# A change to a kernel

A Trainium2 kernel in raw Bass. Each change is traced through the code before it is run; then its result is given, and at the end why.

## The inputs

The reference program's inputs, by name, type and shape:

~~~text
x: float32 [2, 256, 128]
ctx_1024: float32 [2, 512, 128]
L0_attn_w_qkv: float32 [16, 3, 128, 64]
L0_attn_w_o: float32 [1024, 128]
L0_xattn_sim_alpha: float32 [1]
L0_xattn_sim_beta: float32 [1]
L0_ffn_W1: float32 [8, 128, 512]
L0_ffn_b1: float32 [8, 512]
L0_ffn_W2: float32 [8, 512, 128]
L0_ffn_b2: float32 [8, 128]
L0_ffn_Wr: float32 [128, 8]
L0_ffn_br: float32 [8]
~~~

## The kernel

This version passes the check below. Parts that the changes do not touch are left out, as marked.

~~~python
from contextlib import ExitStack
import concourse.bass as bass
from concourse import mybir
F32 = mybir.dt.float32
F32R = mybir.dt.float32r
U32 = mybir.dt.uint32
ALU = mybir.AluOpType
ACT = mybir.ActivationFunctionType
AX_X = mybir.AxisListType.X
P = 128
EPS = 1e-5
def decoder_layer(nc, x, ctx, w_qkv, w_o, sim_alpha, sim_beta, W1, b1, W2, b2, Wr, br, out):
    B, S, D = x.shape
    H, _, _, N = w_qkv.shape
    K = ctx.shape[1]
    E, _, HID = W1.shape
    T = B * S
    TT = T // P
    QT = S // P
    KT = K // P
    PAIRS = H // 2
    STEPS = B * PAIRS
    UNITS = 2 * STEPS
# ... lines 24 to 30 stand in the diff
    PLAIN = 2
    SPLIT = range(FIRST_SPLIT, NE - PLAIN)
    SCALE = float(N) ** -0.5
    assert D == P and N == 64 and S == 256 and B == 2 and K == 512 and HID == 512 and HC == 4
    with ExitStack() as stack:
        def sb(name, shape, dt=F32):
            return stack.enter_context(nc.sbuf_tensor(name, shape, dt))
        def sem(name):
            return stack.enter_context(nc.semaphore(name))
        ident = sb("ident", [P, P])
        ones = sb("ones", [P, 2])
        iota_k = sb("iota_k", [P, K])
        half = sb("half", [P, QT])
        xr = sb("xr", [P, TT, D])
        ctx_sb = sb("ctx_sb", [P, B * KT, D])
        ctx_hi = sb("ctx_hi", [P, B, K], F32R)
        ctx_lo = sb("ctx_lo", [P, B, K], F32R)
        wo = sb("wo", [P, PAIRS, D])
        ab = sb("ab", [P, 2])
        nab = sb("nab", [P, 4])
        with nc.sbuf_tensor("w1raw", [P, NW, HID], F32) as w1raw:
            pass
        w2lo_first = sb("w2lo_first", [P, NW, HC, D], F32R)
        w2hi = sb("w2hi", [P, E - PLAIN, HC, D], F32R)
# ... lines 55 to 63 stand in the diff
        mv = sb("mv", [P, 3, TT, 2])
        vare = sb("vare", [P, 3, TT])
        rstd = sb("rstd", [P, 3, TT])
        xn = sb("xn", [P, TT, D])
        xaT = sb("xaT", [P, T])
        xnT = sb("xnT", [P, T])
        xThi = sb("xThi", [P, T], F32R)
        xTlo = sb("xTlo", [P, T], F32R)
        v = sb("v", [P, TT, H * N])
        nmax = sb("nmax", [P, UNITS, QT])
        den = sb("den", [P, UNITS, QT])
        rden = sb("rden", [P, UNITS, QT])
        probsT = sb("probsT", [P, NPT, QT, S])
        oT = sb("oT", [P, STEPS, S])
        sims = sb("sims", [P, QT, K])
        expn = sb("expn", [P, QT, K])
        thT = sb("thT", [P, KT, S])
# ... lines 81 to 85 left out
        xm = sb("xm", [P, QT, D + 2])
        cnt1 = sb("cnt1", [P, B, KT])
        rcnt = sb("rcnt", [P, B, KT])
        outk = sb("outk", [P, KT, D])
# ... lines 90 to 100 left out
        wgt = sb("wgt", [P, TT, E])
        wgtT = sb("wgtT", [E, T])
        hid = sb("hid", [P, NHID, 2, S])
        with nc.sbuf_tensor("wqkv", [P, 3, H * N], F32) as wqkv, nc.sbuf_tensor("qk", [P, NQK, 2 * S], F32) as qk,                 nc.sbuf_tensor("probs", [P, NP, QT, S], F32) as probs:
            pass
        w2lo = sb("w2lo", [P, 3, HC, D], F32R)
        hid_hi = sb("hid_hi", [P, 4, 2, S], F32R)
        hid_lo = sb("hid_lo", [P, 4, 2, S], F32R)
        warm = sims[:, 0, 0:P]
        def expert(n):
            return n if n < E else (n - E + PLAIN) % E
        EARLY = E - FIRST_SPLIT
        PARTS = [*range(FIRST_SPLIT, E), *range(PLAIN, FIRST_SPLIT)]
# ... lines 114 to 117 left out
        rows = nc.dram_tensor("rows", [B * E, S], F32, kind="Internal").ap()
        wide = probsT[:, :, :, :].rearrange("p n t s -> p (n t) s")
        term = sb("term", [P, 2, S])
        total = sb("total", [P, B, S])
        bank = [stack.enter_context(nc.psum_tensor(f"bank{n}", [P, 512], F32)) for n in range(8)]
        bank_proj, bank_o, bank_m = bank[5:8]
        bank_hidden = [bank[2], bank[0], bank[1], bank[3]]
        bank_expert = [bank_proj, bank_o]
        bank_split = [bank_proj, bank_o, bank_m]
        def split_bank(n):
            return bank_expert[n % 2] if n < E else bank_split[(n - E) % 3]
        FIVE_BANKS = 20
        bank_x = bank[4]
        bank_cross = [bank_m, bank_x]
        def v_bank(n):
            return bank_o if n in (1, 3) else bank_m
        bank_first = [bank_m, bank[3]]
        def proj_bank(s):
            return bank_x if s == 1 else bank_proj
        def unit_bank(u):
            return bank[u % 5] if u < FIVE_BANKS else bank[u % 4]
        def expert_bank(n, g):
            return bank_m if (n, g) == (NE - 1, 1) else bank_expert[n % 2]
        def norm_bank(m):
            return bank_x if NORMS[m][0] == 2 else bank_m
        ld_ctx, ld_wo, ld_ab, ld_small, ld_b1 = (sem(n) for n in ("ld_ctx", "ld_wo", "ld_ab", "ld_small", "ld_b1"))
        ld_first = [sem(f"ld_first{t}") for t in range(QT)]
        ld_second = sem("ld_second")
# ... lines 146 to 151 stand in the diff
        warm_ready = sem("warm_ready")
        ones_ready = sem("ones_ready")
        iota_ready = sem("iota_ready")
        const_ready = sem("const_ready")
        wq_scaled = sem("wq_scaled")
        ehi_ready = sem("ehi_ready")
        elo_ready = sem("elo_ready")
        step_done = sem("step_done")
        var_first = sem("var_first")
        rstd_first = sem("rstd_first")
        var_ready = sem("var_ready")
        rstd_ready = sem("rstd_ready")
        norm_ready = sem("norm_ready")
# ... lines 165 to 169 left out
        b1T_psum = sem("b1T_psum")
        b1_ready = sem("b1_ready")
# ... lines 172 to 195 left out
        tanh_ready = sem("tanh_ready")
        sim_ready = sem("sim_ready")
        simT_psum = sem("simT_psum")
        index_ready = sem("index_ready")
        mask_ready = sem("mask_ready")
        xm_ready = sem("xm_ready")
        agg_psum = sem("agg_psum")
        outk_ready = sem("outk_ready")
        xout_psum = sem("xout_psum")
        x2_ready = sem("x2_ready")
        logit_psum = sem("logit_psum")
        shift_ready = sem("shift_ready")
        lth_ready = sem("lth_ready")
# ... lines 209 to 216 stand in the diff
        hid_lo_ready = sem("hid_lo_ready")
        w2hi_ready = sem("w2hi_ready")
        w2lo_ready = sem("w2lo_ready")
        gathered = sem("gathered")
        wide_ready = [sem(f"wide_ready{n}") for n in range(3)]
        term_ready = sem("term_ready")
        term_added = sem("term_added")
        total_turned = sem("total_turned")
        total_added = sem("total_added")
        eo_psum = sem("eo_psum")
        summed = sem("summed")
        x_t = x.rearrange("b (t p) d -> p (b t) d", p=P)
        out_t = out.rearrange("b (t p) d -> p (b t) d", p=P)
        HALF = H * N // 2
        QUART = HALF // 2
        WPIECES = [(2, 0, HALF), (0, 0, QUART), (1, 0, QUART), (0, QUART, QUART), (1, QUART, QUART),
# ... lines 233 to 239 stand in the diff
        block = stack.enter_context(nc.Block())
        @block.sync
        def _(sp):
            def piece(n):
                a, first, count = WPIECES[n]
                sp.dma_start(wqkv[:, a, first:first + count].rearrange("p (h n) -> p h n", n=N),
                             w_qkv[first // N:(first + count) // N, a].rearrange("h d n -> d h n")).then_inc(ld_w[n], 16)
            def first_layer(e):
                if e >= NW:
                    sp.wait_ge(elo_ready, e - NW + 1)
                sp.dma_start(w1raw[:, e % NW], W1[e]).then_inc(ld_w1[e], 16)
            sp.dma_start(xr[:, 0], x_t[:, 0]).then_inc(ld_first[0], 16)
            for n in range(len(WPIECES)):
                piece(n)
            first_layer(0)
# ... lines 255 to 265 stand in the diff
                first_layer(e)
            for e in range(E):
                sp.dma_start(w2[:, e], W2[e].rearrange("(c p) d -> p c d", p=P)).then_inc(ld_w2[e], 16)
            def gather(b):
                sp.wait_ge(wgtT_ready, b + 1)
                sp.dma_start(rows[b * E:(b + 1) * E], wgtT[:, b * S:(b + 1) * S]).then_inc(gathered, 16)
                sp.wait_ge(gathered, 16 * (b + 1))
            def widen(k):
                b, e, count, at, taken = WIDE[k]
                if taken:
                    sp.wait_ge(term_ready, taken)
                sp.dma_start(wide[:, at:at + count], rows[b * E + e:b * E + e + count].partition_broadcast(P))\
                    .then_inc(wide_ready[k], 16)
# ... lines 279 to 283 left out
            for t in range(TT):
                if t < QT:
                    sp.wait_ge(total_added, 1)
                else:
                    sp.wait_ge(summed, SUMS + t % QT + 1)
                sp.dma_start(out_t[:, t], xr[:, t]).then_inc(stored, 16)
            sp.wait_ge(stored, 16 * TT)
        @block.gpsimd
        def _(pool):
            def scale_queries(m):
                n = QPIECES[m]
                _, first, count = WPIECES[n]
                pool.wait_ge(ld_w[n], 16)
                nc.gpsimd.tensor_scalar(wqkv[:, 0, first:first + count], wqkv[:, 0, first:first + count], SCALE, 1.0,
                                        ALU.mult, ALU.mult).then_inc(wq_scaled, 1)
# ... lines 299 to 314 left out
            def normalise(u):
                pool.wait_ge(rden_ready, u + 1)
                for t in range(QT):
                    last = nc.gpsimd.tensor_scalar(probs[:, u % NP, t], probs[:, u % NP, t], rden[:, u, t:t + 1], 1.0,
                                                   ALU.mult, ALU.mult)
                last.then_inc(probs_ready, 1)
            def offset_exponential(t):
                pool.wait_ge(expn_ready, t + 1)
                nc.gpsimd.tensor_scalar(expn[:, t % QT], expn[:, t % QT], -1.0, -1.0, ALU.mult, ALU.add)\
                    .then_inc(offset_ready, 1)
            def sigmoid(q):
# ... lines 326 to 328 left out
                nc.gpsimd.tensor_scalar(half_rows, half_rows, 0.5, 0.5, ALU.mult, ALU.add).then_inc(sim_ready, 1)
# ... lines 330 to 354 left out
            def add_term(n):
                m, b = SPLIT.index(n), n // E
                pool.wait_ge(term_ready, m + 1)
                if terms_added(m) and m != EARLY + 1:
                    pool.wait_ge(term_added, terms_added(m))
                nc.gpsimd.tensor_tensor(total[:, b], total[:, b], term[:, m % 2], ALU.add).then_inc(term_added, 1)
            def scale_and_offset():
                pool.wait_ge(ld_ab, 32)
                nc.gpsimd.tensor_scalar(nab[:, 0:2], ab[:, :], -1.0, None, ALU.mult)
                nc.gpsimd.tensor_scalar(nab[:, 2:4], ab[:, :], 0.5, None, ALU.mult).then_inc(const_ready, 1)
            nc.gpsimd.memset(ident[:, :], 0.0).then_inc(zeroed, 1)
# ... lines 366 to 368 left out
            nc.gpsimd.affine_select(out=ident[:, :], in_=ident[:, :], compare_op=ALU.not_equal, fill=1.0,
# ... lines 370 to 435 left out
        def _(act):
            act.dma_start(xr[:, 1], x_t[:, 1]).then_inc(ld_first[1], 16)
            act.wait_ge(ld_first[0], 16)
            act.dma_start(xr[:, QT:TT], x_t[:, QT:TT]).then_inc(ld_second, 16)
# ... lines 440 to 442 left out
            def copy_xaT(b):
                act.wait_ge(xT_psum, b)
                nc.scalar.activation(xaT[:, b * S:(b + 1) * S], bank_m[:, 0:S], ACT.Copy).then_inc(xaT_ready, 1)
# ... lines 446 to 449 left out
            def exponentials(u):
# ... lines 451 to 453 left out
                for t in range(QT):
                    last = nc.scalar.activation(probs[:, u % NP, t], unit_bank(u)[:, t * S:(t + 1) * S], ACT.Exp,
                                                bias=nmax[:, u, t:t + 1], accum_out=den[:, u, t:t + 1])
                last.then_inc(exp_ready, 1)
# ... lines 458 to 463 left out
            def copy_x2nT(b):
                act.wait_ge(xT_psum, (2, 4)[b])
                nc.scalar.activation(xThi[:, b * S:(b + 1) * S], bank_m[:, 0:S], ACT.Copy).then_inc(x2hi_ready, 1)
# ... lines 467 to 480 left out
            def copy_x3nT(b):
                act.wait_ge(xT_psum, (3, 5)[b])
                nc.scalar.activation(xnT[:, b * S:(b + 1) * S], bank_x[:, 0:S], ACT.Copy).then_inc(x3nT_ready, 1)
# ... lines 484 to 487 left out
            def gelu(p):
                if p == 0:
                    act.wait_ge(b1_ready, 1)
# ... lines 491 to 493 left out
                for i in range(2):
                    c = HC * expert(p // 2) + 2 * (p % 2) + i
                    last = nc.scalar.activation(hid[:, p % NHID, i], bank_hidden[p % 4][:, i * S:(i + 1) * S], ACT.Gelu,
                                                bias=b1s[:, c:c + 1])
                last.then_inc(h_ready, 1)
# ... lines 499 to 541 left out
        def _(pe):
# ... lines 543 to 550 left out
            def turn_first(t):
                pe.wait_ge(norm_ready, t + 1)
                nc.tensor.transpose(bank_first[t][:, 0:P], xn[:, t], ident[:, :]).then_inc(xT_first, 1)
            def turn_tiles(m, src):
# ... lines 555 to 559 left out
                for g in range(QT):
                    pe.wait_ge(norm_ready, m * QT + g + 1)
                    last = nc.tensor.transpose(norm_bank(m)[:, g * P:(g + 1) * P], src[:, b * QT + g], ident[:, :])
                last.then_inc(xT_psum, 1)
            def project_v(n):
# ... lines 565 to 575 left out
                elif n in (5, 6):
                    pe.wait_ge(ctxT_ready, n - 4)
                elif n == 7:
# ... lines 579 to 581 left out
            def project(s):
# ... lines 583 to 587 left out
                elif j < PAIRS // 2:
# ... lines 589 to 595 left out
                for a in range(2):
                    last = nc.tensor.matmul(proj_bank(s)[:, a * S:(a + 1) * S], wqkv[:, a, j * P:(j + 1) * P],
                                            xaT[:, b * S:(b + 1) * S], start=True, stop=True)
                last.then_inc(proj_psum, 1)
            def scores(s):
# ... lines 601 to 603 left out
                elif s >= 2:
                    pe.wait_ge(pT_ready, 2 * s - 3)
                for t in range(QT):
                    for hh in range(2):
                        u, r = 2 * s + hh, slice(hh * N, (hh + 1) * N)
                        last = nc.tensor.matmul(unit_bank(u)[:, t * S:(t + 1) * S], qk[r, s % NQK, t * P:(t + 1) * P],
                                                qk[r, s % NQK, S:2 * S], start=True, stop=True)
                        if t == QT - 1:
                            last.then_inc(scores_ready, 1)
            def turn(u):
                pe.wait_ge(probs_ready, u + 1)
                for c in range(QT):
                    for t in range(QT):
                        last = nc.tensor.transpose(unit_bank(u)[:, c * S + t * P:c * S + (t + 1) * P],
                                                   probs[:, u % NP, t, c * P:(c + 1) * P], ident[:, :])
                last.then_inc(pT_psum, 1)
            def attend(s):
# ... lines 621 to 626 left out
                for c in range(QT):
                    for hh in range(2):
                        h = 2 * j + hh
                        last = nc.tensor.matmul(bank_o[hh * N:(hh + 1) * N, s % 2 * S:(s % 2 + 1) * S], v[:, b * QT + c, h * N:(h + 1) * N],
                                                probsT[:, (2 * s + hh) % NPT, c], start=(c == 0), stop=(c == QT - 1))
                last.then_inc(av_done, 1)
            def project_out(b, first, count):
                if first == 0:
                    if b == 0:
                        pe.wait_ge(b1_ready, 1)
                        pe.wait_ge(ld_wo, 16)
                    else:
                        pe.wait_ge(x2_ready, b)
                for j in range(first, first + count):
                    s = b * PAIRS + j
                    pe.wait_ge(oT_ready, s + 1)
                    for g in range(QT):
                        last = nc.tensor.matmul(bank_m[:, g * P:(g + 1) * P], oT[:, s, g * P:(g + 1) * P], wo[:, j],
                                                start=(j == 0 and g == 0), stop=(j == PAIRS - 1), skip_group_check=True)
                if first + count == PAIRS:
                    last.then_inc(out_done, 1)
            def turn_context(b):
                pe.wait_ge(ld_ctx, 16)
                if b == 0:
                    values_copied(4)
                else:
                    values_copied(5)
                for c in range(KT):
# ... lines 655 to 669 stand in the diff
                nc.tensor.matmul(dst, xTlo[:, tok], ctx_hi[:, b], start=False, stop=True).then_inc(sim_psum, 1)
            def similarity_turned(q):
                b, c2 = q // 2, q % 2
                pe.wait_ge(sims_ready, QT * (b + 1))
                for i in range(2):
                    c = 2 * c2 + i
                    for g in range(QT):
                        last = nc.tensor.transpose(bank_cross[c2][:, i * S + g * P:i * S + (g + 1) * P],
                                                   sims[:, g, c * P:(c + 1) * P], ident[:, :])
                last.then_inc(simT_psum, 1)
            def aggregate(b):
                pe.wait_ge(xm_ready, QT * (b + 1))
                pe.wait_ge(mask_ready, QT * (b + 1))
                for c in range(KT):
                    c2, i = c // 2, c % 2
                    pe.wait_ge(tanh_ready, 2 * b + c2 + 1)
                    at = i * (D + 2)
                    for g in range(QT):
                        m = mask[:, g, c * P:(c + 1) * P]
                        last = nc.tensor.matmul(bank_cross[c2][:, at:at + D + 2], m, xm[:, g], start=(g == 0),
                                                stop=(g == QT - 1))
                    if i == 1:
                        last.then_inc(agg_psum, 1)
            def cross_out(b):
                for c in range(KT):
                    pe.wait_ge(outk_ready, 2 * b + c // 2 + 1)
                    pe.wait_ge(sim_ready, 2 * b + c // 2 + 1)
                    for g in range(QT):
                        last = nc.tensor.matmul(bank_m[:, g * P:(g + 1) * P], thT[:, c, g * P:(g + 1) * P], outk[:, c],
                                                start=(c == 0 and g == 0), stop=(c == KT - 1), skip_group_check=True)
# ... lines 700 to 706 stand in the diff
                                            start=True, stop=True)
                last.then_inc(logit_psum, 1)
            def turn_weights(b):
                pe.wait_ge(wgt_ready, b + 1)
# ... lines 711 to 723 stand in the diff
                    pe.wait_ge(x3_split, b + 1)
                if p < 4:
                    pe.wait_ge(pT_ready, UNITS)
                else:
                    pe.wait_ge(h_ready, p - 3)
                if b == 0:
                    pe.wait_ge(elo_ready, e + 1)
                tok = slice(b * S, (b + 1) * S)
                for i in range(2):
                    cols = slice((p % 2 * 2 + i) * P, (p % 2 * 2 + i + 1) * P)
                    dst = bank_hidden[p % 4][:, i * S:(i + 1) * S]
                    nc.tensor.matmul(dst, w1hi[:, e, cols], xThi[:, tok], start=True, stop=False)
                    nc.tensor.matmul(dst, w1hi[:, e, cols], xTlo[:, tok], start=False, stop=False)
                    last = nc.tensor.matmul(dst, w1lo[:, e, cols], xThi[:, tok], start=False, stop=True)
                last.then_inc(h_psum, 1)
            def expert_out_split(n):
                m, j = SPLIT.index(n), PARTS.index(expert(n))
                pe.wait_ge(w2lo_ready, j + 1)
                if n < FIRST_SPLIT + 2:
                    pe.wait_ge(summed, QT * (n - 1))
                elif n < E + 2:
                    pe.wait_ge(term_ready, m - 1)
                elif n == E + 2:
                    pe.wait_ge(x2_ready, B)
                else:
                    pe.wait_ge(term_ready, m - 2)
                for c in range(HC):
                    pe.wait_ge(hid_lo_ready, 2 * m + c // 2 + 1)
                    k = (2 * m + c // 2) % 4
                    dst = split_bank(n)[:, 0:S]
                    nc.tensor.matmul(dst, w2hi[:, j, c], hid_hi[:, k, c % 2], start=(c == 0), stop=False)
                    nc.tensor.matmul(dst, w2hi[:, j, c], hid_lo[:, k, c % 2], start=False, stop=False)
                    last = nc.tensor.matmul(dst, w2_rest(j)[:, c], hid_hi[:, k, c % 2], start=False, stop=(c == HC - 1))
# ... lines 757 to 765 stand in the diff
            def expert_out(n):
                b, e = n // E, expert(n)
                pe.wait_ge(h_ready, 2 * n + 2)
                if b == 0:
                    pe.wait_ge(ld_w2[e], 16)
                if n == 0:
                    pe.wait_ge(qk_ready, STEPS)
                elif n == 1:
                    pe.wait_ge(oT_ready, STEPS)
                elif n < SPLIT[0]:
                    pe.wait_ge(summed, QT * (n - 1))
                elif n == SPLIT[-1] + 1:
                    pe.wait_ge(term_ready, len(SPLIT) - 2)
                else:
                    pe.wait_ge(term_ready, len(SPLIT))
                if n == NE - 1:
                    pe.wait_ge(x2_ready, B)
                for g in range(QT):
                    for c in range(HC):
                        last = nc.tensor.matmul(expert_bank(n, g)[:, g * P:(g + 1) * P],
                                                hid[:, (2 * n + c // 2) % NHID, c % 2, g * P:(g + 1) * P], w2[:, e, c],
                                                start=(c == 0), stop=(c == HC - 1))
                    if n == NE - 1 or g == QT - 1:
                        last.then_inc(eo_psum, 1)
            pe.wait_ge(warm_ready, 1)
            keep_busy(10)
            pe.wait_ge(identity_ready, 1)
# ... lines 793 to 839 left out
                    similarity_turned(1)
            project_out(1, 0, 3)
            turn_tiles(3, xn)
            project_out(1, 3, 3)
            logits(0)
            attend(STEPS - 2)
            attend(STEPS - 1)
            hidden(0)
            project_out(1, 6, 2)
            hidden(1)
            hidden(2)
            hidden(3)
            for n in range(NE):
# ... lines 853 to 859 stand in the diff
                    turn_total(0)
                if n == NE - 1:
                    turn_total(1)
                if n in SPLIT:
                    expert_out_split(n)
                else:
                    expert_out(n)
                if n == 6:
                    logits(1)
                if n + 2 < NE:
                    hidden(2 * n + 4)
                if n == 0:
                    turn_tiles(4, xn)
                if n == 4:
                    cross_out(1)
                if n + 2 < NE:
                    hidden(2 * n + 5)
                if n == 5:
                    turn_tiles(5, xn)
                if n == 2:
                    similarity_turned(2)
                    similarity_turned(3)
                if n == 3:
# ... lines 883 to 890 stand in the diff
            step_of = {}
            def done(ins):
                steps[0] += 1
                ins.then_inc(step_done, 1)
                return steps[0]
            def after(step):
                dve.wait_ge(step_done, step)
            def layernorm_stats(m, src):
                n, b = NORMS[m]
                for t in range(b * QT, (b + 1) * QT):
                    s = done(nc.vector.bn_stats(stats[:, n, t], src[:, t]))
                after(s)
                for t in range(b * QT, (b + 1) * QT):
                    s = done(nc.vector.bn_aggr(mv[:, n, t], stats[:, n, t]))
                after(s)
                nc.vector.tensor_scalar(vare[:, n, b * QT:(b + 1) * QT], mv[:, n, b * QT:(b + 1) * QT, 1], EPS, None,
                                        ALU.add).then_inc(var_ready, 1)
            def first_stats(t):
                after(done(nc.vector.bn_stats(stats[:, 0, t], xr[:, t])))
                after(done(nc.vector.bn_aggr(mv[:, 0, t], stats[:, 0, t])))
                nc.vector.tensor_scalar(vare[:, 0, t:t + 1], mv[:, 0, t, 1:2], EPS, None, ALU.add).then_inc(var_first, 1)
            def first_apply(t):
                dve.wait_ge(rstd_first, t + 1)
                nc.vector.tensor_scalar(xn[:, t], xr[:, t], mv[:, 0, t, 0:1], rstd[:, 0, t:t + 1],
                                        ALU.subtract, ALU.mult).then_inc(norm_ready, 1)
            def layernorm_apply(m, src, dst):
                n, b = NORMS[m]
                dve.wait_ge(rstd_ready, m)
                for t in range(b * QT, (b + 1) * QT):
                    nc.vector.tensor_scalar(dst[:, t], src[:, t], mv[:, n, t, 0:1], rstd[:, n, t:t + 1],
                                            ALU.subtract, ALU.mult).then_inc(norm_ready, 1)
# ... lines 922 to 930 left out
            def row_max(u):
                dve.wait_ge(scores_ready, u + 1)
                nc.vector.tensor_reduce(nmax[:, u], unit_bank(u).rearrange("p (t s) -> p t s", s=S), AX_X, ALU.max,
# ... lines 934 to 940 left out
            def residual(b):
                dve.wait_ge(out_done, b + 1)
                g = slice(b * QT, (b + 1) * QT)
                nc.vector.tensor_tensor(xr[:, g], bank_m[:, 0:S].rearrange("p (t d) -> p t d", d=D), xr[:, g],
                                        ALU.add).then_inc(x1_ready, 1)
                dve.wait_ge(x1_ready, b + 1)
                layernorm_stats(2 + 2 * b, xr)
            def add_normalised(b):
                m = 2 + 2 * b
                g = slice(b * QT, (b + 1) * QT)
                dve.wait_ge(norm_ready, QT * (m + 1))
                step_of["normalised added", b] = done(nc.vector.tensor_tensor(xr[:, g], xr[:, g], xn[:, g], ALU.add))
# ... lines 953 to 958 left out
            def largest(t):
                dve.wait_ge(offset_ready, t + 1)
                step_of["largest", t] = done(nc.vector.max(top8[:, t], expn[:, t % QT]))
            def choose(t):
                after(step_of["largest", t])
                s = done(nc.vector.max_index(idx8[:, t], top8[:, t], expn[:, t % QT]))
                step_of["similarity", t] = done(nc.vector.reciprocal(smax[:, t:t + 1], top8[:, t, 0:1]))
                after(s)
                nc.vector.tensor_copy(idxf[:, t:t + 1], idx8[:, t, 0:1]).then_inc(index_ready, 1)
            def weight_token(t):
# ... lines 969 to 972 left out
                nc.vector.tensor_scalar(xm[:, g, 0:D], xn[:, t], smax[:, t:t + 1], -1.0, ALU.mult, ALU.mult)\
                    .then_inc(xm_ready, 1)
            def context_rows(b):
                if b:
                    dve.wait_ge(xout_psum, b)
                for c2 in range(2):
                    dve.wait_ge(agg_psum, 2 * b + c2 + 1)
                    rows = slice(2 * c2, 2 * c2 + 2)
                    sums = bank_cross[c2][:, 0:2 * (D + 2)].rearrange("p (c d) -> p c d", d=D + 2)
                    counted = done(nc.vector.tensor_scalar(cnt1[:, b, rows], sums[:, :, D], 1.0, None, ALU.add))
                    done(nc.vector.tensor_tensor(outk[:, rows], sums[:, :, 0:D],
                                                 ctx_sb[:, b * KT + 2 * c2:b * KT + 2 * c2 + 2], ALU.add))
                    after(counted)
                    after(done(nc.vector.reciprocal(rcnt[:, b, rows], cnt1[:, b, rows])))
                    nc.vector.tensor_tensor(outk[:, rows], outk[:, rows], rcnt[:, b, rows].unsqueeze(2).to_broadcast([P, 2, D]),
                                            ALU.mult).then_inc(outk_ready, 1)
            def cross_residual(b):
                g = slice(b * QT, (b + 1) * QT)
                dve.wait_ge(xout_psum, b + 1)
                after(step_of["normalised added", b])
                nc.vector.tensor_tensor(xr[:, g], bank_m[:, 0:S].rearrange("p (t d) -> p t d", d=D), xr[:, g],
                                        ALU.add).then_inc(x2_ready, 1)
                dve.wait_ge(x2_ready, b + 1)
                layernorm_stats(3 + 2 * b, xr)
            def rest_x2(b):
                tok = slice(b * S, (b + 1) * S)
                dve.wait_ge(x2hi_ready, b + 1)
                nc.vector.tensor_tensor(xTlo[:, tok], bank_m[:, 0:S], xThi[:, tok].bitcast(F32), ALU.subtract)\
                    .then_inc(x2_split, 1)
            def split_x3(b):
                tok = slice(b * S, (b + 1) * S)
                dve.wait_ge(x3nT_ready, b + 1)
                after(done(nc.vector.tensor_copy(xThi[:, tok], xnT[:, tok])))
                nc.vector.tensor_tensor(xTlo[:, tok], xnT[:, tok], xThi[:, tok].bitcast(F32), ALU.subtract)\
                    .then_inc(x3_split, 1)
# ... lines 1008 to 1014 stand in the diff
                    s = done(nc.vector.max(lg8[:, t], lg[:, t]))
                after(s)
                nc.vector.tensor_tensor(lsh[:, g], lg[:, g], lg8[:, g, 0:1].to_broadcast([P, QT, E]),
                                        ALU.subtract).then_inc(shift_ready, 1)
                step_of["kept experts", b] = done(nc.vector.tensor_tensor(keep[:, g], lg[:, g],
                                                                          lg8[:, g, 1:2].to_broadcast([P, QT, E]), ALU.is_ge))
            def router_weights(b):
                g = slice(b * QT, (b + 1) * QT)
                dve.wait_ge(lth_ready, b + 1)
                after(step_of["kept experts", b])
                after(done(nc.vector.tensor_scalar(lden[:, g], lth[:, g], -1.0, 1.0, ALU.mult, ALU.add)))
                after(done(nc.vector.reciprocal(lrec[:, g], lden[:, g])))
                after(done(nc.vector.scalar_tensor_tensor(out=lex[:, g], in0=lth[:, g], scalar=1.0, in1=lrec[:, g],
                                                          op0=ALU.add, op1=ALU.mult)))
                after(done(nc.vector.tensor_tensor(wun[:, g], lex[:, g], keep[:, g], ALU.mult)))
                after(done(nc.vector.tensor_reduce(wsum[:, g], wun[:, g], AX_X, ALU.add)))
                after(done(nc.vector.reciprocal(wrec[:, g], wsum[:, g])))
                nc.vector.tensor_tensor(wgt[:, g], wun[:, g], wrec[:, g].unsqueeze(2).to_broadcast([P, QT, E]),
                                        ALU.mult).then_inc(wgt_ready, 1)
            def copy_wgtT(b):
                dve.wait_ge(wgtT_psum, b + 1)
                nc.vector.tensor_copy(wgtT[:, b * S:(b + 1) * S], bank_x[0:E, 0:S]).then_inc(wgtT_ready, 1)
            def copy_context(b):
                dve.wait_ge(ctxT_psum, b + 1)
                after(done(nc.vector.tensor_copy(ctx_hi[:, b], bank_m[:, :])))
                nc.vector.tensor_tensor(ctx_lo[:, b], bank_m[:, :], ctx_hi[:, b].bitcast(F32), ALU.subtract)\
# ... lines 1041 to 1056 stand in the diff
                nc.vector.tensor_tensor(hid_lo[:, k % 4], hid[:, (2 * n + half) % NHID], hid_hi[:, k % 4].bitcast(F32),
                                        ALU.subtract).then_inc(hid_lo_ready, 1)
            def weight_split(n):
                m, b = SPLIT.index(n), n // E
                first = m in (0, EARLY)
                dve.wait_ge(eo_psum, n + 1)
                if m == 0:
                    dve.wait_ge(wide_ready[0], 16)
                elif m == EARLY:
                    dve.wait_ge(wide_ready[1], 16)
                elif m == E:
# ... lines 1068 to 1080 stand in the diff
            def weight_expert(n):
                b, e = n // E, expert(n)
# ... lines 1083 to 1090 stand in the diff
                    t = b * QT + g
                    if n == NE - 1 or g == 0:
# ... lines 1093 to 1100 stand in the diff
            nc.vector.memset(warm, 1.0).then_inc(warm_ready, 1)
            dve.wait_ge(const_ready, 2)
            nc.vector.tensor_copy(xm[:, :, D:D + 2],
                                  ones[:, :].unsqueeze(1).to_broadcast([P, QT, 2])).then_inc(ones_ready, 1)
            for t in range(QT):
                dve.wait_ge(ld_first[t], 16)
                first_stats(t)
            for t in range(QT):
                first_apply(t)
            dve.wait_ge(ld_second, 16)
            layernorm_stats(1, xr)
            copy_qk(0)
            copy_qk(1)
            for k in range(TWOS):
                s, u = 2 * k, 4 * k
                if k == 5:
                    layernorm_apply(2, xr, xn)
# ... lines 1118 to 1128 left out
                elif k < 6:
# ... lines 1130 to 1149 left out
                if k == 0:
                    layernorm_apply(1, xr, xn)
# ... lines 1152 to 1154 left out
                    copy_v(7)
                    copy_b1()
                if k == 5:
                    largest(0)
                    choose(0)
                    largest(1)
                    choose(1)
                if k == 6:
                    context_rows(0)
            cross_residual(0)
            layernorm_apply(3, xr, xn)
            split_x3(0)
            router_shift(0)
# ... lines 1168 to 1184 stand in the diff
                if n == 2:
                    largest(3)
                    choose(3)
                    weight_token(3)
                if n == 3:
                    rest_hidden(4, 0)
                    rest_hidden(4, 1)
                    context_rows(1)
                    rest_hidden(5, 0)
                    rest_hidden(5, 1)
            weight_split(4)
            cross_residual(1)
            rest_hidden(6, 0)
            layernorm_apply(5, xr, xn)
            rest_hidden(6, 1)
            weight_split(5)
            split_x3(1)
            router_shift(1)
            rest_hidden(7, 0)
            rest_hidden(7, 1)
            weight_split(6)
            router_weights(1)
            for n in range(E, NE - PLAIN):
                rest_hidden(n, 0)
                rest_hidden(n, 1)
                if n == E:
# ... lines 1211 to 1219 stand in the diff
            weight_split(SPLIT[-1])
            add_total(1)
            weight_expert(NE - 2)
            weight_expert(NE - 1)
_INS = ["x", "ctx_1024", "L0_attn_w_qkv", "L0_attn_w_o", "L0_xattn_sim_alpha", "L0_xattn_sim_beta",
        "L0_ffn_W1", "L0_ffn_b1", "L0_ffn_W2", "L0_ffn_b2", "L0_ffn_Wr", "L0_ffn_br"]
def kernel(**inputs):
    import numpy as np
    import concourse.bacc as bacc
    from concourse.bass_utils import run_bass_kernel_spmd
    nc = bacc.Bacc("TRN2", target_bir_lowering=False, num_devices=1)
    arrays, args = {}, []
    for name in _INS:
# ... lines 1233 to 1239 left out
~~~

## The check

Each version is built for the chip and then run in the instruction-level simulator with its race detector on. The run must end, and the outputs must be finite and agree with the reference within bounds. A version can fail by a data race, a semaphore race, a deadlock, NaN or inf, wrong values, a read of memory that it has not written, or a refusal by the build. The simulator fills memory that was never written with NaN and refuses most reads of bytes that still belong to an earlier tile. The race detector takes semaphore waits and drains, with what follows from them, as order. Queue order serves between TensorE's matmuls and transposes, except in the row-tile case below; on another engine it does not order a compute instruction's write after an earlier compute instruction's read, whatever the distance. It also counts as data races, when nothing orders them, two engines on one PSUM bank and 32-partition quadrant, reads included; two matmuls from different row tiles of one tiling mode into one bank and quadrant; and two Pool instructions in which different Q7 cores both read or both write the same 16 partitions, the cores being counted from each operand's start partition. A wait on an engine's compute instruction covers its earlier compute instructions. Most reads of SBUF or PSUM bytes last written under another tensor's name are refused, padding included.

## Change 1, to the kernel above

~~~diff
--- before.py
+++ after.py
@@ -24,7 +24,6 @@
     HC = HID // P
     CH = E * HC
     NE = B * E
-    BIASED = 1
     FIRST_SPLIT = 4
     NQK, NP, NPT, NHID, NW = 3, 4, 4, 4, 4
     TWOS = STEPS // 2
@@ -55,9 +54,9 @@
         w1hi = sb("w1hi", [P, E, HID], F32R)
         w1lo = sb("w1lo", [P, E, HID], F32R)
         w2 = sb("w2", [P, E, HC, D])
-        b1s = sb("b1s", [P, CH])
-        b1r = sb("b1r", [CH, P])
-        b2s = sb("b2s", [E, D])
+        b1s = sb("b1s", [P, CH + E])
+        b1r = sb("b1r", [CH + E, P])
+        b2r = sb("b2r", [P, FIRST_SPLIT, D])
         wr = sb("wr", [P, E])
         brb = sb("brb", [P, E])
         stats = sb("stats", [P, 3, TT, 6])
@@ -146,6 +145,7 @@
         ld_w = [sem(f"ld_w{n}") for n in range(8)]
         ld_w1 = [sem(f"ld_w1_{n}") for n in range(E)]
         ld_w2 = [sem(f"ld_w2_{n}") for n in range(E)]
+        ld_bias = sem("ld_bias")
         stored = sem("stored")
         identity_ready = sem("identity_ready")
         zeroed = sem("zeroed")
@@ -209,8 +209,6 @@
         wgt_ready = sem("wgt_ready")
         wgtT_psum = sem("wgtT_psum")
         wgtT_ready = sem("wgtT_ready")
-        bias_psum = sem("bias_psum")
-        bias_ready = sem("bias_ready")
         h_psum = sem("h_psum")
         h_ready = sem("h_ready")
         hid_hi_ready = sem("hid_hi_ready")
@@ -233,7 +231,9 @@
                    (2, HALF, HALF), (0, HALF, HALF), (1, HALF, HALF)]
         QPIECES = [n for n, piece in enumerate(WPIECES) if piece[0] == 0]
         VPIECES = [(0, 0), (1, 0), (0, 1), (1, 1), (2, 0), (3, 0), (2, 1), (3, 1)]
-        SUMS = QT * (FIRST_SPLIT + PLAIN - 1)
+        SUMS_FIRST = QT * 2 * FIRST_SPLIT
+        SUMS_BIASES = SUMS_FIRST + QT * PLAIN
+        SUMS = SUMS_BIASES + QT * (PLAIN - 1)
         WIDE = [(0, FIRST_SPLIT, EARLY, 0, 0), (1, PLAIN, E - EARLY, EARLY, 0),
                 (1, PLAIN + E - EARLY, EARLY - PLAIN, 0, EARLY - PLAIN)]
         NORMS = [(0, 0), (0, 1), (1, 0), (2, 0), (1, 1), (2, 1)]
@@ -255,11 +255,12 @@
             sp.dma_start(ctx_sb[:, :, :], ctx.rearrange("b (c p) d -> p (b c) d", p=P)).then_inc(ld_ctx, 16)
             for e in range(1, NW):
                 first_layer(e)
-            sp.dma_start(b1r[:, :], b1.rearrange("e (c p) -> (e c) p", p=P)).then_inc(ld_b1, 16)
+            sp.dma_start(b1r[0:CH], b1.rearrange("e (c p) -> (e c) p", p=P)).then_inc(ld_b1, 16)
+            sp.dma_start(b1r[CH:CH + E], b2).then_inc(ld_b1, 16)
             sp.dma_start(wo[:, :, :], w_o.rearrange("(c p) d -> p c d", p=P)).then_inc(ld_wo, 16)
             sp.dma_start(ab[:, 0:1], sim_alpha.partition_broadcast(P)).then_inc(ld_ab, 16)
             sp.dma_start(ab[:, 1:2], sim_beta.partition_broadcast(P)).then_inc(ld_ab, 16)
-            sp.dma_start(b2s[:, :], b2).then_inc(ld_small, 16)
+            sp.dma_start(b2r[:, :], b2[0:FIRST_SPLIT].partition_broadcast(P)).then_inc(ld_bias, 16)
             sp.dma_start(wr[:, :], Wr).then_inc(ld_small, 16)
             sp.dma_start(brb[:, :], br.partition_broadcast(P)).then_inc(ld_small, 16)
             for e in range(NW, E):
@@ -655,15 +656,15 @@
                     last = nc.tensor.transpose(bank_m[:, c * P:(c + 1) * P], ctx_sb[:, b * KT + c], ident[:, :])
                 last.then_inc(ctxT_psum, 1)
             def turn_b1():
-                pe.wait_ge(ld_b1, 16)
+                pe.wait_ge(ld_b1, 32)
                 values_copied(7)
-                nc.tensor.transpose(bank_m[:, 0:CH], b1r[:, :], ident[0:CH, 0:CH]).then_inc(b1T_psum, 1)
+                nc.tensor.transpose(bank_m[:, 0:CH + E], b1r[:, :], ident[0:CH + E, 0:CH + E]).then_inc(b1T_psum, 1)
             def similarity(t):
                 pe.wait_ge(x2_split, t // QT + 1)
                 if t == 1:
                     pe.wait_ge(pT_ready, FIVE_BANKS)
                 if t == TT - 1:
-                    pe.wait_ge(bias_ready, 1)
+                    pe.wait_ge(wgtT_ready, 1)
                 dst, tok, b = bank_cross[t % QT][:, :], slice(t * P, (t + 1) * P), t // QT
                 nc.tensor.matmul(dst, xThi[:, tok], ctx_hi[:, b], start=True, stop=False)
                 nc.tensor.matmul(dst, xThi[:, tok], ctx_lo[:, b], start=False, stop=False)
@@ -700,7 +701,7 @@
                 last.then_inc(xout_psum, 1)
             def logits(b):
                 pe.wait_ge(x3nT_ready, b + 1)
-                pe.wait_ge(ld_small, 48)
+                pe.wait_ge(ld_small, 32)
                 for g in range(QT):
                     t = b * QT + g
                     last = nc.tensor.matmul(bank_x[:, g * E:(g + 1) * E], xnT[:, t * P:(t + 1) * P], wr[:, :],
@@ -711,13 +712,6 @@
                 for g in range(QT):
                     last = nc.tensor.transpose(bank_x[0:E, g * P:(g + 1) * P], wgt[:, b * QT + g], ident[:, :])
                 last.then_inc(wgtT_psum, 1)
-            def biases(b):
-                pe.wait_ge(wgtT_ready, b + 1)
-                for g in range(QT):
-                    t = b * QT + g
-                    last = nc.tensor.matmul(bank_x[:, g * P:(g + 1) * P], wgtT[:, t * P:(t + 1) * P], b2s[:, :],
-                                            start=True, stop=True)
-                last.then_inc(bias_psum, 1)
             def hidden(p):
                 b, e = p // (2 * E), expert(p // 2)
                 if p % (2 * E) == 0:
@@ -757,9 +751,10 @@
                 last.then_inc(eo_psum, 1)
             def turn_total(b):
                 pe.wait_ge(term_added, terms_added(len(SPLIT) if b else EARLY))
-                pe.wait_ge(bias_ready, B)
                 if b:
                     pe.wait_ge(total_added, 1)
+                else:
+                    pe.wait_ge(wgtT_ready, B)
                 for g in range(QT):
                     last = nc.tensor.transpose(bank_x[:, g * P:(g + 1) * P], total[:, b, g * P:(g + 1) * P], ident[:, :])
                 last.then_inc(total_turned, 1)
@@ -853,7 +848,6 @@
                 if n == 0:
                     turn_weights(0)
                 if n == 1:
-                    biases(0)
                     similarity(2)
                     similarity(3)
                 if n == E + 2:
@@ -883,8 +877,6 @@
                     aggregate(1)
                 if n == 7:
                     turn_weights(1)
-                if n == 8:
-                    biases(1)
         @block.vector
         def _(dve):
             steps = [0]
@@ -1008,7 +1000,7 @@
             def router_shift(b):
                 g = slice(b * QT, (b + 1) * QT)
                 dve.wait_ge(logit_psum, b + 1)
-                dve.wait_ge(ld_small, 48)
+                dve.wait_ge(ld_small, 32)
                 after(done(nc.vector.tensor_tensor(lg[:, g], bank_x[:, 0:QT * E].rearrange("p (t e) -> p t e", e=E),
                                                    brb[:, :].unsqueeze(1).to_broadcast([P, QT, E]), ALU.add)))
                 for t in range(b * QT, (b + 1) * QT):
@@ -1041,16 +1033,21 @@
                     .then_inc(ctxT_ready, 1)
             def copy_b1():
                 dve.wait_ge(b1T_psum, 1)
-                nc.vector.tensor_copy(b1s[:, :], bank_m[:, 0:CH]).then_inc(b1_ready, 1)
-            def add_biases(b, n):
-                dve.wait_ge(bias_psum, b + 1)
-                if b == 0:
-                    dve.wait_ge(summed, QT * n)
-                else:
+                nc.vector.tensor_copy(b1s[:, :], bank_m[:, 0:CH + E]).then_inc(b1_ready, 1)
+            def add_bias(b, e, done):
+                if b == 0 and e == 0:
+                    dve.wait_ge(ld_bias, 16)
+                    dve.wait_ge(wgt_ready, 1)
+                    dve.wait_ge(x2_ready, 1)
+                if b and e == 0:
+                    dve.wait_ge(wgt_ready, B)
                     dve.wait_ge(x2_ready, B)
-                g = slice(b * QT, (b + 1) * QT)
-                nc.vector.tensor_tensor(xr[:, g], bank_x[:, 0:S].rearrange("p (t d) -> p t d", d=D), xr[:, g],
-                                        ALU.add).then_inc(bias_ready, 1)
+                for g in range(QT):
+                    t = b * QT + g
+                    if done:
+                        dve.wait_ge(summed, b * SUMS_FIRST + QT * (done - 1) + g + 1)
+                    nc.vector.scalar_tensor_tensor(out=xr[:, t], in0=b2r[:, e], scalar=wgt[:, t, e:e + 1], in1=xr[:, t],
+                                                   op0=ALU.mult, op1=ALU.add).then_inc(summed, 1)
             def rest_hidden(n, half):
                 k = 2 * SPLIT.index(n) + half
                 dve.wait_ge(hid_hi_ready, k + 1)
@@ -1068,13 +1065,13 @@
                     dve.wait_ge(wide_ready[2], 16)
                 if m >= 2 and not first and terms_added(m - 1):
                     dve.wait_ge(term_added, terms_added(m - 1))
-                nc.vector.tensor_tensor(total[:, b] if first else term[:, m % 2], split_bank(n)[:, 0:S], wide[:, m % E],
-                                        ALU.mult).then_inc(term_ready, 1)
+                e = expert(n)
+                nc.vector.scalar_tensor_tensor(out=total[:, b] if first else term[:, m % 2], in0=split_bank(n)[:, 0:S],
+                                               scalar=b1s[:, CH + e:CH + e + 1], in1=wide[:, m % E], op0=ALU.add, op1=ALU.mult)\
+                    .then_inc(term_ready, 1)
             def add_total(b):
                 dve.wait_ge(total_turned, b + 1)
-                dve.wait_ge(bias_ready, B)
-                if b == 0:
-                    dve.wait_ge(summed, QT * FIRST_SPLIT)
+                dve.wait_ge(summed, SUMS_BIASES if b else SUMS_FIRST)
                 g = slice(b * QT, (b + 1) * QT)
                 nc.vector.tensor_tensor(xr[:, g], bank_x[:, 0:S].rearrange("p (t d) -> p t d", d=D), xr[:, g],
                                         ALU.add).then_inc(total_added, 1)
@@ -1083,8 +1080,6 @@
                 if n == 0 or n == NE - PLAIN:
                     dve.wait_ge(wgt_ready, b + 1)
                     dve.wait_ge(x2_ready, b + 1)
-                if n == BIASED:
-                    dve.wait_ge(bias_ready, b + 1)
                 if n == NE - 2:
                     dve.wait_ge(total_added, B)
                 for g in range(QT):
@@ -1093,8 +1088,8 @@
                         dve.wait_ge(eo_psum, n + g + 1)
                     if n == NE - 1:
                         dve.wait_ge(summed, SUMS - QT + g + 1)
-                    elif 0 < n < E:
-                        dve.wait_ge(summed, QT * (n - 1) + g + 1)
+                    elif n < E:
+                        dve.wait_ge(summed, QT * (n + (1, 2, 3, 3)[n]) + g + 1)
                     nc.vector.scalar_tensor_tensor(out=xr[:, t], in0=expert_bank(n, g)[:, g * P:(g + 1) * P],
                                                    scalar=wgt[:, t, e:e + 1], in1=xr[:, t], op0=ALU.mult, op1=ALU.add)\
                         .then_inc(summed, 1)
@@ -1168,17 +1163,20 @@
             copy_two(STEPS - 2)
             router_weights(0)
             residual(1)
+            add_bias(0, 0, 0)
             copy_wgtT(0)
             layernorm_apply(4, xr, xn)
+            add_bias(0, 1, 1)
             for n in range(FIRST_SPLIT):
                 weight_expert(n)
                 if n == 0:
                     rest_x2(1)
                     add_normalised(1)
-                    add_biases(0, BIASED)
                     copy_similarity(2)
                     copy_similarity(3)
+                    add_bias(0, 2, 3)
                 if n == 1:
+                    add_bias(0, 3, 5)
                     largest(2)
                     choose(2)
                     weight_token(2)
@@ -1211,9 +1209,11 @@
                     copy_wgtT(1)
                     weight_split(n - 1)
                 elif n == E + 1:
-                    add_biases(1, 0)
+                    add_bias(1, 0, 0)
                 else:
                     weight_split(n - 2)
+                if n == E + 2:
+                    add_bias(1, 1, 1)
                 if n == E + 3:
                     add_total(0)
             weight_split(SPLIT[-2])
~~~

### Trace

**Step 1. Hunks in order.**
- `BIASED` goes.
- `b1s` becomes [P, CH+E], `b1r` becomes [CH+E, P], `b2s` goes and `b2r` [P, 4, D] comes.
- Semaphore `ld_bias` is added; `bias_psum` and `bias_ready` go.
- `SUMS` is split into `SUMS_FIRST`, `SUMS_BIASES` and `SUMS`.
- SP: b2 is loaded into `b1r[CH:CH+E]` (`ld_b1` now totals 32) and broadcast into `b2r` (`ld_bias`); `ld_small` now totals 32.
- PE: `turn_b1` is widened, `similarity` and `turn_total` wait on `wgtT_ready`, `logits` waits for 32, and `biases` goes with its calls.
- DVE: `copy_b1` is widened, `add_bias` replaces `add_biases`, `weight_split` adds a bias scalar, and the waits of `add_total` and `weight_expert` and the call sites change.

**Step 2. Shapes.** `wide` has NPT·QT = 8 rows. The WIDE entries fill 4 from EARLY, so E = 8, EARLY = 4, NE = 16, CH = 32 and SPLIT = 4..13. `expert(8..15)` is 2..7, 0, 1. The transpose takes `b1r` [40,128] with `ident[0:40, 0:40]` into `bank_m[:, 0:40]`, which is 160 bytes of one 2 KiB bank. Column 32+e of `b1s` is then b2[e] laid over partitions. Both halves of `b1r` are loaded before `pe.wait_ge(ld_b1, 32)`, which only both DMAs can meet. Growth is about 1.5 KiB a partition; the total cannot be formed from the printed lines.

**Step 3. Arithmetic of the bias.** Splits n = 4..7 add b2[4..7] in `weight_split`, and `add_bias(0, 0..3)` covers experts 0..3. Splits 8..13 cover experts 2..7 of batch 1, and `add_bias(1, 0)` and `add_bias(1, 1)` cover 0 and 1. Every expert is counted once, and `b2r` holds indices 0..3, which suffices. `scalar_tensor_tensor` has one PSUM tensor input, `split_bank(n)`, so the single-PSUM-input rule holds.

**Step 4. Is `b1s[:, CH+e]` ordered for the DVE read?** The DVE writes it in `copy_b1` and never visibly waits on `b1_ready`. The Trainium skill says the VectorE drain does not make a read after write safe. `weight_split` waits `eo_psum`, raised by a PE that passed `pe.wait_ge(b1_ready, 1)` in `project_out(0, ...)`. Ordered through PE.

**Step 5. `b2r`, `ld_small` and `xr`.** `add_bias(0,0,0)` waits `ld_bias` 16, `wgt_ready` 1 and `x2_ready` 1. Might it overwrite `xr` before `layernorm_apply(3)` has read it? `split_x3(0)` waited on `x3nT_ready`, which follows PE's transposes of that `xn`, so the read is covered. For batch 1, `split_x3(1)` does the same after `layernorm_apply(5)`. `ld_small` has two DMAs left, and both printed waits ask for 32.

**Step 6. Counts of `summed` on DVE, QT = 2.**
- `add_bias(0,0,0)` makes 1, 2.
- `add_bias(0,1,1)` waits 1, 2 and makes 3, 4.
- `weight_expert(0)` waits 2·1+g+1 = 3, 4 and makes 5, 6.
- `add_bias(0,2,3)` waits 5, 6 and makes 7, 8.
- `weight_expert(1)` waits 2·3+g+1 = 7, 8 and makes 9, 10.
- `add_bias(0,3,5)` waits 9, 10 and makes 11, 12.
- `weight_expert(2)` waits 11, 12 and makes 13, 14; `weight_expert(3)` waits 13, 14 and makes 15, 16 = SUMS_FIRST.
- `add_bias(1,0,0)` makes 17, 18; `add_bias(1,1,1)` waits 17, 18 and makes 19, 20 = SUMS_BIASES.
- `weight_expert(14)` makes 21, 22; `weight_expert(15)` waits 21, 22 and makes 23, 24.

The stores wait SUMS+1 and SUMS+2 = 23 and 24. The DVE and SP users agree.

**Step 7. Do the PE users of `summed` agree?** Two PE waits are outside the diff: `elif n < SPLIT[0]: pe.wait_ge(summed, QT * (n - 1))` in `expert_out` and `pe.wait_ge(summed, QT * (n - 1))` in `expert_out_split` for n = 4, 5. They guard reuse of `bank_expert[n % 2]`. Before the change, 2 meant `weight_expert(0)` finished, and 4 meant `weight_expert(1)` finished. Now 2 and 4 are reached by the first two `add_bias` calls, which read neither bank. Each case needs another cover.

**Step 8. n = 2, `bank_proj`, read by `weight_expert(0)`.** At n = 1, PE ran `similarity(2)`, which waits `x2_split` ≥ 2. That comes from `rest_x2(1)`, behind `weight_expert(0)` on DVE. Covered.

**Step 9. n = 3, `bank_o`, read by `weight_expert(1)` (summed 9, 10).** The wait asks for 4, which `add_bias(0,1,1)` meets. PE between `expert_out(1)` and `expert_out(3)` does this:
- `hidden(6)` and `hidden(7)`: `h_ready` 3 and 4, `elo_ready`.
- `expert_out(2)`: `h_ready` 6, `summed` 2.
- `hidden(8)` and `hidden(9)`: `h_ready` 5 and 6, `elo_ready` 5.
- `similarity_turned(2)` and `(3)`: `sims_ready` 4, from `copy_similarity` in the n == 0 block, before `weight_expert(1)`.
- `expert_out(3)`: `h_ready` 8, `ld_w2[3]`.

What DVE publishes after `weight_expert(1)` is `index_ready` and `xm_ready`; PE meets `xm_ready` only in `aggregate(1)`, behind `expert_out(3)`. `gelu(7)` needs PE's `hidden(7)` and a free `hid` slot, neither a result of `weight_expert(1)`. Its wait lines 491 to 493 and part of ACT's order are left out, so an incidental cover cannot be excluded, but no printed line supplies one.

So PE writes `bank_o[:, 0:256]` while DVE may still read it, in the same bank and all four quadrants. The Trainium skill's PSUM page says such an overlap raises a collision rather than stalling.

**Step 10. n = 4 and 5.** `expert_out_split(4)` asks for 6 where `weight_expert(2)` ends at 14, but `aggregate(1)` waits `xm_ready` 4 from `weight_token(3)`, behind `weight_expert(2)`. `expert_out_split(5)` asks for 8 where 16 is meant, but `cross_out(1)` waits `outk_ready` from `context_rows(1)`, behind `weight_expert(3)`. Both are covered by accident.

**Step 11. `bank_x`.** `similarity(3)` waits `wgtT_ready` 1 after `turn_weights(0)`, and `turn_total(0)` waits `wgtT_ready` 2, so the copies out are done. `turn_total(1)` waits `total_added`. No fault there.

**Step 12. Weighing.** Indices, loads and DVE counts agree. The stale PE wait at n = 3 leaves the write of `bank_o` by `expert_out(3)` unordered with the read by `weight_expert(1)`. The race detector needs only the missing order, so it should report this before any wrong value is compared. No wait cycle was found. Forecast: a data race on PSUM bank 6, with the left-out ACT lines as the remaining doubt.

Verdict before the run: it fails with a data race (chance of passing: 10 in 100).

### Result

The version failed with a data race.

~~~text
PsumBankConflict: PSUM bank conflict (core 0): PE WRITE(bank6) and the earlier DVE READ(bank6) both use PSUM bank 6, partitions 0-31, and nothing orders them: the earlier instruction is DVE instruction #191 and engine PE is only synchronized with DVE instructions through #187.
Prior Instruction I-2404 : DVE TensorScalarPtr wait:S[summed]>=8 out=[dt.float32@xr_set+128:[[512, 128], [1, 128]]] in=[dt.float32@bank6_set+128:[[512, 128], [1, 128]], dt.float32@wgt_set+9:[[32, 128], [1, 1]], dt.float32@xr_set+128:[[512, 128], [1, 128]]] op0=AluOpType.mult reverse0=False op1=AluOpType.add reverse1=False apply_transpose=False is_tensor_scalar_addr=False is_scalar_tensor_tensor=True is_tensor_tensor_scan=False negate_second_output=False  update:S[summed]++1
Current Instruction I-1595 :  PE Matmult wait:S[summed]>=4 out=[dt.float32@bank6_set:[[512, 128], [1, 128]]] in=[dt.float32@w2_set+1536:[[4096, 128], [1, 128]], dt.float32@hid_set+1024:[[2048, 128], [1, 128]]] start_tensor_calc=True stop_tensor_calc=False tile_size=(128, 128) tile_position=(0, 0) 
~~~

## Trying a fix

Step 9 found it: the DVE read waiting `summed`>=8 on `bank6_set+128` and `wgt_set+9` is `weight_expert(1)`, g = 1; the PE Matmult waiting >=4 with `w2_set+1536` is `expert_out(3)`. PE needs 10 there; steps 8 and 10's stale counts become 6, 14 and 16.

~~~diff
--- before.py
+++ after.py
@@ -735,5 +735,5 @@
                 pe.wait_ge(w2lo_ready, j + 1)
                 if n < FIRST_SPLIT + 2:
-                    pe.wait_ge(summed, QT * (n - 1))
+                    pe.wait_ge(summed, QT * (n + 3))
                 elif n < E + 2:
                     pe.wait_ge(term_ready, m - 1)
@@ -769,5 +769,5 @@
                     pe.wait_ge(oT_ready, STEPS)
                 elif n < SPLIT[0]:
-                    pe.wait_ge(summed, QT * (n - 1))
+                    pe.wait_ge(summed, QT * (2 * n - 1))
                 elif n == SPLIT[-1] + 1:
                     pe.wait_ge(term_ready, len(SPLIT) - 2)
~~~

The waits become 6 and 10 for `expert_out(2)` and `expert_out(3)`, and 14 and 16 for the splits 4 and 5, each the count at which the bank's last reader has finished. Those readers need only `eo_psum` of earlier outputs and PE work issued before the waits, so no cycle appears. The remaining risk is a second fault hidden behind the first, in `bank_x` or in a left-out line; passing is the likelier outcome. Chance of passing: 85 in 100.

The patched version passed the check.

The run confirms that the counts close the reported race and hide no second one in the simulator; the patched version was not run on a chip. The patch cures the fault, keeps the whole change and gives up no overlap that the kernel above had. The 6, 14 and 16 were not tested alone. "Those readers need only `eo_psum`" is too narrow: `add_bias(0, 0, 0)`, ahead of them, also waits for `ld_bias`, `wgt_ready` and `x2_ready`.

## Why change 1 failed

The deciding rule, that a TensorE write and a VectorE read of one bank and quadrant need an order, is in the message and in the Trainium skill's PSUM page. Before the change only `weight_expert` raised `summed` this early, so PE's count marked the end of a bank read. That page measures such an overlap as `PSUM_COLLISION` with wrong data, so a chip is exposed whenever the two meet (not run).

The trace in hindsight. The forecast before the first run was right, by the reported cause. Step 9 decided it, and the counts of steps 6 to 8 and 10 recompute correctly.

A statement of step 9 is false, "What DVE publishes after `weight_expert(1)` is `index_ready` and `xm_ready`": `add_bias(0,3,5)` also raises `summed` to 11 and 12, and `largest(2)` and `choose(2)` raise `step_done`, though no printed PE line awaits any of these before `expert_out(3)`.

Step 9 left open a cover in the unprinted ACT lines; "only synchronized with DVE instructions through #187" closes that. The message names no other pair, and the patched version no longer rests on the accidental covers of steps 8 and 10.

To carry over. When a change adds increments to a semaphore that serves as a progress count, recompute every wait on it, those outside the diff included, and check that the value still marks the end of the access that the wait guards, here the read of a PSUM bank, or that another order covers that access.
